# A change to a kernel

A Trainium2 kernel in raw Bass. Each change is traced through the code before it is run; then its result is given, and at the end why.

## The inputs

From the reference program:

~~~python
kernel_name = 'mk_metaformer_d1_conv_nchw256_r2_3d605d'
~~~

The reference program's inputs, by name, type and shape:

~~~text
x: float32 [16, 128, 32, 32]
L0_conv_m1_Win: float32 [2048, 1024]
L0_conv_m1_convw: float32 [1024, 1, 4]
L0_conv_m1_convb: float32 [1024]
L0_conv_m1_Wx: float32 [68, 1024]
L0_conv_m1_Wdt: float32 [1024, 64]
L0_conv_m1_bdt: float32 [1024]
L0_conv_m1_Alog: float32 [1024, 2]
L0_conv_m1_D: float32 [1024]
L0_conv_m1_Wout: float32 [1024, 1024]
L0_conv_m2_Win: float32 [2048, 1024]
L0_conv_m2_convw: float32 [1024, 1, 4]
L0_conv_m2_convb: float32 [1024]
L0_conv_m2_Wx: float32 [68, 1024]
L0_conv_m2_Wdt: float32 [1024, 64]
L0_conv_m2_bdt: float32 [1024]
L0_conv_m2_Alog: float32 [1024, 2]
L0_conv_m2_D: float32 [1024]
L0_conv_m2_Wout: float32 [1024, 1024]
L0_conv_ln1_g: float32 [1024]
L0_conv_ln1_b: float32 [1024]
L0_conv_ln2_g: float32 [1024]
L0_conv_ln2_b: float32 [1024]
L0_conv_W_mid: float32 [128, 128]
L0_conv_W_spa: float32 [1024, 1024]
L0_conv_b_spa: float32 [1024]
L0_conv_W_res: float32 [128, 128]
L0_ffn_W_gat: float32 [128, 16]
L0_ffn_att_src: float32 [4, 4]
L0_ffn_att_dst: float32 [4, 4]
L0_ffn_b_gat: float32 [16]
L0_ffn_ln_gamma: float32 [16]
L0_ffn_ln_beta: float32 [16]
L0_ffn_W1: float32 [4, 128, 256]
L0_ffn_b1: float32 [4, 256]
L0_ffn_W2: float32 [4, 256, 128]
L0_ffn_b2: float32 [4, 128]
L0_ffn_edge_index: int32 [2, 524288]
~~~

## The kernel

This version passes the check below. Parts that the changes do not touch are left out, as marked.

~~~python
from contextlib import ExitStack
import concourse.bass as bass
from concourse import mybir
ALU = mybir.AluOpType
ACT = mybir.ActivationFunctionType
AX = mybir.AxisListType
F32 = mybir.dt.float32
BF16 = mybir.dt.bfloat16
I32 = mybir.dt.int32
P = 128
LOG_P = 7
B, C, S = 16, 128, 1024
NT = B * C
KC = S // P
DTR, NST, DCONV = 64, 2, 4
XD = DTR + 2 * NST
QW = 512
NQ = NT // QW
HALF = S // QW
M = B * S
LOG_M = 14
NE = 524288
BINS = M // P
HEADS, EXP = 4, 4
H16 = HEADS * EXP
FH = 2
D2 = 256
BIG = 1e30
LOG_E, LOG_F = 19, 12
KF = 1 << LOG_F
KEY_BIAS = 1 << 30
KEY_DST = 15
KEY_EDGE = 1 << 14
LAST_KEY = 0x60000000
KEY_LAST = 14
# ... lines 36 to 38 left out
FR = 64
LOG_FR = 6
LOG_2FR = 7
FD = 48
LOG_GROUP = 5
THIRD = 21846
WIDE = 2 * FR
WINDOW = P + FR
ROW = H16 + 2 * HEADS
TR = 256
SUMS = HEADS * (EXP + 1)
OUTS = SUMS + HEADS
class Chain:
    def __init__(self, eng, sem, base=0):
        self.eng, self.sem, self.base, self.n = eng, sem, base, 0
    def mark(self, ins):
        self.n += 1
        ins.then_inc(self.sem, 1)
        return self.n
    def wait(self, mark):
        self.eng.wait_ge(self.sem, self.base + mark)
    def __call__(self, ins, wait_apart=None):
        self.n += 1
        ins.then_inc(self.sem, 1)
        if wait_apart:
            wait_apart(self.eng, (self.sem, self.base + self.n))
        else:
            self.eng.wait_ge(self.sem, self.base + self.n)
    def end(self, per):
        assert self.n == per, (self.n, per)
# ... lines 69 to 81 left out
def sides(keys, s, b, half):
    r = 1 << b
    if s > b:
        at = keys.rearrange("p (n s m b r) -> p n s m b r", s=2, m=1 << (s - b - 1), b=2, r=r)
        return [at[:, :, half, :, x, :] for x in range(2)]
    at = keys.rearrange("p (b s r) -> p b s r", b=2, s=2)
    return [at[:, x, half, :] for x in range(2)]
NI = 2 * NQ
NJ = KC * NI
SCAN_AT = 9
# ... lines 92 to 97 stand in the diff
PRE_TICKS = (2,) * 4 + (4, 5) * 6
EARLY_TICKS = (4,) * 15
# ... lines 100 to 111 left out
AHEAD = 8
RES = 8
# ... lines 114 to 116 left out
def sort_places(plan):
    stages, groups = {}, {}
    tick, turn, last = 0, 0, None
# ... lines 120 to 124 left out
    for n, (kind, _, _) in enumerate(plan):
# ... lines 126 to 139 left out
def unit_chunks(t, y):
    s, d = divmod(t - OUT_AT, KC)
    at = UNITS * d + UNITS // 3 * y
    return [4 * KC * s + u for u in range(at, at + UNITS // 3) if u < 4 * KC and 0 <= s < NI]
def program(nc, a, stop=99):
# ... lines 145 to 147 left out
    def sem(name):
        return ctx.enter_context(nc.semaphore(name))
    def first_sem(name):
        first_sems.append(stage.enter_context(nc.semaphore(name)))
        return first_sems[-1]
    with ctx:
        stage = ctx.enter_context(ExitStack())
        def sb(name, shape, dt, where=None):
            return (where or ctx).enter_context(nc.sbuf_tensor(name, shape, dt))
        def ps(name, shape, dt, where=None):
            return (where or ctx).enter_context(nc.psum_tensor(name, shape, dt))
        sorted_d, first_d, len_d, sums_d, r_d, sz_d, xt_d, v_d, tab_d = (
            scr[k] for k in ("sorted", "first", "len", "sums", "r", "sz", "xt", "v", "tab"))
        s_passed = sem("s_passed")
        def wait_apart(eng, *waits):
            for sem_, n in waits:
                eng.wait_ge(sem_, n)
            eng.sem_inc(s_passed, 1)
# ... lines 166 to 169 left out
        row_pos, b_pos, end_at = (places[:, n:n + 1] for n in range(3))
        b_over = places[0:1, 3:4]
        bin_key = sb("bin_key", [P, 4], I32)
        rounds_i = sb("rounds_i", [1, 1], I32)
# ... lines 174 to 182 stand in the diff
        stages, groups = sort_places(plan)
        turns = [n for n, step in enumerate(plan) if step[0] == TURN]
        done_at = [0]
        for kind, _, _ in plan:
# ... lines 187 to 189 left out
        def half_done(n, half):
            kind, s, _ = plan[n - 1]
            return done_at[n - 1] + (done_at[n] - done_at[n - 1]) // 2 * (half + 1) if s == LOG_F - 1 else done_at[n]
        with ExitStack() as st, nc.Block() as block:
            w = [{k: a[f"m{m}_{k}"] for k in ("WinT", "convw", "convb", "WxT", "WdtT", "bdt", "Alog", "D", "WoutT")}
# ... lines 195 to 201 stand in the diff
            gz = sb("gz", [P, 2, QW], F32, st)
# ... lines 203 to 292 left out
            s_oc = first_sem("s_oc")
# ... lines 294 to 319 left out
            s_h = first_sem("s_h")
# ... lines 321 to 326 stand in the diff
                per = KC + 1 + 2 * NST
# ... lines 328 to 334 left out
            mids_at = {(e + 1 + (n % 4 == 2), (3, 6, 3, 6)[n % 4]): n for n, e in enumerate(ends[:B])}
            outs_at = {e + 1 + (n % 4 == 2): n for n, e in enumerate(ends)}
            rests_at = {e - (n % 4 != 2): n for n, e in enumerate(ends) if n >= B}
# ... lines 338 to 343 stand in the diff
            len_row = last_keys[0:1, 0:3 * P].rearrange("x (o p) -> x o p", p=P)
# ... lines 345 to 357 left out
            def _(sp):
                def load_in(n):
                    if n < 2 * NJ:
# ... lines 361 to 364 left out
                        at = (j % KC) * P + z * S
                        sp.dma_start(w_in[:, n % WIN], w[layer(j // KC)]["WinT"].rearrange("(k p) n -> p k n", p=P)
                                     [:, :, at:at + P]).then_inc(s_win[n % WIN], 16)
                def load_out(c):
                    if c < KC * 2 * B:
                        if c >= WOUT:
                            sp.wait_ge(s_oc, c - WOUT + 1)
# ... lines 372 to 374 left out
                def load_dt(j):
                    if 0 <= j < NJ:
                        if j >= 2:
                            sp.wait_ge(s_dtm, dt_use(j - 2) + 1)
                        at = (j % KC) * P
                        sp.dma_start(w_dt[:, j % 2], w[layer(j // KC)]["WdtT"][:, at:at + P]).then_inc(s_wdt[j % 2], 16)
# ... lines 381 to 446 left out
                for t in range(STEPS):
# ... lines 448 to 524 left out
                    if t == TOK_AT - 2:
# ... lines 526 to 528 left out
                        sp.wait_ge(s_oc, 4 * KC * (NI - 2))
                        sp.dma_start(w_row[:, 0:H16], a["W_gat"]).then_inc(s_tw, 16)
# ... lines 531 to 538 left out
            def _(g):
# ... lines 540 to 546 left out
                g.affine_select(out=ident[:], in_=ident[:], compare_op=ALU.not_equal, fill=1.0, base=0,
                                pattern=[[-1, P]], channel_multiplier=1).then_inc(s_const, 1)
# ... lines 549 to 552 left out
                for x in range(3):
                    if x == 2:
                        g.wait_ge(s_rowi, 2)
                    g.indirect_dma_start(row_of[x].bitcast(I32), None,
                                         sorted_d[0:NE, :].rearrange("(r c) o -> r (c o)", c=KF),
                                         bass.IndirectOffsetOnAxis(ap=row_i[:, x:x + 1], axis=0)).then_inc(s_rows, 16)
# ... lines 559 to 571 left out
                g.wait_ge(s_oc, 4 * KC * (NI - 2))
# ... lines 573 to 578 stand in the diff
                    else:
                        g.wait_ge(s_v, b + 1)
                    g.tensor_tensor(xw[b % 3], xv[b % 2] if b < DIRECT else xo[b % 2], xw[b % 3], ALU.add).then_inc(s_add, 1)
# ... lines 582 to 587 left out
            def _(t_):
                def turn(place):
                    if place in groups:
                        n, g = groups[place]
                        old = keys[keys_in(turns[n])]
# ... lines 593 to 751 left out
            def _(s_):
                def turned(place):
                    if place in groups:
                        n, g = groups[place]
                        new = keys[1 - keys_in(turns[n])]
# ... lines 757 to 939 left out
            def _(v):
# ... lines 941 to 1040 left out
                def norm_second(n):
# ... lines 1042 to 1045 left out
                    v.tensor_scalar(sn, out_ps[:, 2 * (n % 2):2 * (n % 2) + 2].rearrange("p h n -> p (h n)"),
                                    mv[:, n % 2, 0:1], rstd[:, 0:1], ALU.subtract, ALU.mult).then_inc(s_ls, 1)
# ... lines 1048 to 1076 left out
                def table_rows(b):
                    if 0 <= b < B:
                        v.wait_ge(s_h, b + 1)
# ... lines 1080 to 1085 stand in the diff
                    if place in seconds_at:
                        norm_second(seconds_at[place])
# ... lines 1088 to 1120 left out
                v.copy_predicated(first, high, dst_i.bitcast(F32)).then_inc(s_keys, 1)
# ... lines 1122 to 1125 left out
                        if q == 1:
                            statistics(b + 2)
# ... lines 1128 to 1149 stand in the diff
                            op = v.tensor_scalar(before[:, y], firsts, bounds[:, y:y + 1], None, ALU.is_lt)
# ... lines 1151 to 1154 left out
                    if t == SEARCH + 2:
                        v.wait_ge(s_rows, 32)
                        rows_before(0)
                        v.sem_inc(s_rowi, 1)
                        rows_before(1)
                    if t == SEARCH + 3:
                        v.wait_ge(s_rows, 48)
                        rows_before(2)
                        ck(v.scalar_tensor_tensor(out=ends_f[:], in0=row_f[:], scalar=float(KF), in1=n_in[:],
                                                  op0=ALU.mult, op1=ALU.add))
# ... lines 1165 to 1171 stand in the diff
                        ends = len_row.rearrange("x o p -> x (o p)")
                        ck(v.tensor_tensor(len_f, ends[:, 2 * P:3 * P], ends[:, P:2 * P], ALU.subtract))
# ... lines 1174 to 1177 left out
                        v.sem_inc(s_rnd, 1)
# ... lines 1179 to 1187 left out
        n_last = sb("n_last", [P, BINS], F32)
# ... lines 1189 to 1199 stand in the diff
        s_fell = sem("s_fell")
# ... lines 1201 to 1205 left out
        s_turned = sem("s_turned")
        s_copied = sem("s_copied")
        s_under = sem("s_under")
        s_mw = sem("s_mw")
# ... lines 1210 to 1221 left out
        at = 3 * EXP * QW
# ... lines 1223 to 1229 left out
        two = tokens[:, at:at + 2 * BINS * HEADS].rearrange("p (x n h) -> p x n h", x=2, h=HEADS)
        at += 2 * BINS * HEADS
# ... lines 1232 to 1268 stand in the diff
            place_f = sb("place_f", [P, BINS], F32, st)
# ... lines 1270 to 1279 stand in the diff
            sink = sb("sink", [P, HEADS, F1], F32, st)
            logit = sb("logit", [P, HEADS, F1], F32, st)
# ... lines 1282 to 1285 left out
            keep_ps = ps("keep_ps", [P, 3 * QW], F32, st)
            keep = keep_ps[:, 0:SUMS * F1].rearrange("p (h e f) -> p h e f", h=HEADS, e=EXP + 1)
            add = sb("add", [P, HEADS, EXP + 1, F1], F32, st)
            run = sb("run", [P, OUTS, F1], F32, st)
            dist_f = sb("dist_f", [P, FR], F32, st)
            dist = sb("dist", [P, FR], I32, st)
# ... lines 1292 to 1314 stand in the diff
            def rounds(eng):
                return eng.value_load(rounds_i[0:1, 0:1], min_val=1, max_val=(NE + P + 2 * FD) // (2 * FD))
            def lists(eng):
# ... lines 1318 to 1325 stand in the diff
                with nc.allow_non_contiguous_dma(reason="four columns of the table"):
                    sp.dma_start(dst_n[:], tab_d[:, H16 + HEADS:ROW].rearrange("(p n) h -> p n h", p=P)).then_inc(s_mw, 16)
                sp.dma_start(row_last[:], tab_d[M - 1:M, :].partition_broadcast(P)
                             .rearrange("p o n -> p (o n)")).then_inc(s_mw, 16)
# ... lines 1330 to 1333 left out
                with nc.allow_non_contiguous_dma(reason="a number of each partition"):
                    sp.dma_start(len_d[0:1, :].rearrange("o p -> p o"), rem[:]).then_inc(s_remd, 16)
# ... lines 1336 to 1339 left out
                sp.wait_ge(s_mw, 96)
# ... lines 1341 to 1347 left out
            def _(t):
# ... lines 1349 to 1357 left out
                t.wait_ge(s_mw, 96)
                hidden(0)
                for n in range(NQ_ALL * EXP):
# ... lines 1361 to 1367 left out
                    for c in range(QW // P):
                        for f in range(FH):
                            last = t.matmul(y_ps[:, n % 2, c * P:(c + 1) * P], hid[:, n % 2, f, c * P:(c + 1) * P],
                                            w2[:, e, f, :], start=False,
                                            stop=(c == QW // P - 1 and f == FH - 1))
# ... lines 1373 to 1388 stand in the diff
                                         bass.IndirectOffsetOnAxis(ap=b_at[:, 0:1], axis=0)).then_inc(s_last, 16)
                def load_last():
                    g.indirect_dma_start(b_k[:], None, sorted_d[:, :],
                                         bass.IndirectOffsetOnAxis(ap=b_at[:, 0:1], axis=0)).then_inc(s_last, 16)
                def gather(y, n):
                    for t in range(n):
                        g.indirect_dma_start(got[:, y, t, :], None, tab_d[:, :],
                                             bass.IndirectOffsetOnAxis(ap=src_at[:, y, t:t + 1], axis=0))\
                            .then_inc(s_got[y], 16)
# ... lines 1398 to 1404 stand in the diff
                g.memset(hold0[:], 0.0)
# ... lines 1406 to 1413 left out
                g.iota(place_f[:], pattern=[[1, BINS]], base=0, channel_multiplier=0,
                       allow_small_or_imprecise_dtypes=True)
                g.memset(sums[:, 1], 0.0).then_inc(s_block, 1)
                g.memset(sums[:, 0], 0.0).then_inc(s_gc, 1)
                g.sem_inc(s_free, 1)
# ... lines 1419 to 1423 left out
                def pair(first, begin=False):
                    for y in range(2):
                        g.wait_ge(s_idx, 1)
                        g.sem_clear(s_idx)
# ... lines 1428 to 1442 left out
                wait_apart(g, (s_app, 32 * n + 32 * PAIRS + 16))
# ... lines 1444 to 1499 stand in the diff
                    for n in range(0, BINS, part):
                        mark = b_mark[:, n:n + part].bitcast(F32).unsqueeze(2).to_broadcast([P, part, FR])
# ... lines 1502 to 1504 left out
                def count_first(ck):
                    n_all = FIRST_LAST
                    node, bit, node_f, far_f, here, gone = (work[:, n * BINS:(n + 1) * BINS] for n in range(6))
# ... lines 1508 to 1514 stand in the diff
                    v.memset(list_f[:, 0:1], 0.0)
                    ck(v.tensor_scalar(b_first[:, 0:n_all], b_first[:, 0:n_all], list_at[:, 0:1], float(BINS), ALU.subtract,
# ... lines 1517 to 1524 left out
                    for b in range(LOG_LIST):
                        d = 1 << b
                        if d < n_all:
                            ck(v.tensor_scalar(list_i[:, 0:n_all], list_w, b, 1, ALU.logical_shift_right, ALU.bitwise_and))
                            ck(v.copy_predicated(list_w[:, 0:n_all - d], list_i[:, d:n_all], list_w[:, d:n_all]), wait_apart)
# ... lines 1530 to 1536 left out
                    ck(v.copy_predicated(word[0], bit, gone), wait_apart)
                    for n, b in enumerate(range(LOG_P - 1, -1, -1)):
                        d = 1 << b
                        old, new = word[n % 2], word[(n + 1) % 2]
                        v.tensor_copy(new, old)
                        ck(v.tensor_scalar(bit, old, b, 1, ALU.logical_shift_right, ALU.bitwise_and))
                        ck(v.copy_predicated(new, bit, gone), wait_apart)
                        ck(v.copy_predicated(new[:, d:BINS], bit[:, 0:BINS - d], old[:, 0:BINS - d]), wait_apart)
# ... lines 1545 to 1552 left out
                def count_more():
                    with v.Fori(0, lists(v)) as i:
# ... lines 1555 to 1557 left out
                        v.sem_inc(s_more, 1)
                        v.wait_ge(s_last, 16 * i + 32)
                        count(ck, b_k[:])
                        v.sem_clear(s_list)
# ... lines 1562 to 1568 stand in the diff
                    v.tensor_scalar(sink[:, :, 1:F1], spread(start, HEADS), -BIG, None, ALU.mult)
                    ck(v.tensor_tensor_scan(dist_f[:], one_f[:, 0:FR], follows[:], 0.0, ALU.mult, ALU.add))
                    ck(v.tensor_tensor(dist[:], dist_f[:], start, ALU.mult))
                    for b in range(LOG_FR):
                        d = 1 << b
                        ck(v.tensor_scalar(hop[:, b], dist[:], b, 1, ALU.logical_shift_right, ALU.bitwise_and), wait_apart)
                        if b + 1 < LOG_FR:
                            ck(v.copy_predicated(dist[:, 0:FR - d], hop[:, b, d:FR], dist[:, d:FR]))
                    old = first_n[:, :, 0:FR]
                    for b in range(LOG_FR - 1, -1, -1):
                        d = 1 << b
                        new = (under, fall)[b % 2][:]
                        ck(v.tensor_copy(new, old), wait_apart)
                        ck(v.copy_predicated(new[:, :, d:FR], hop[:, b, d:FR].unsqueeze(1).to_broadcast([P, HEADS, FR - d]),
                                             old[:, :, 0:FR - d]))
                        old = new
# ... lines 1585 to 1590 left out
                    for b in range(LOG_2FR):
                        d = 1 << b
                        ck(v.copy_predicated(first_n[:, :, 0:WINDOW - d], hop_n[:, b:b + 1].unsqueeze(2)
                                             .to_broadcast([P, HEADS, WINDOW - d]), first_n[:, :, d:WINDOW]), wait_apart)
                    v.wait_ge(s_turned, 1)
                    v.sem_clear(s_turned)
# ... lines 1597 to 1600 left out
                    v.tensor_tensor(under[:], logit[:, :, 1:F1], peak[:, :, 1:F1], ALU.subtract).then_inc(s_under, 1)
# ... lines 1602 to 1616 left out
                    for b in range(LOG_FR):
                        d = 1 << b
                        ck(v.copy_predicated(run[:, :, 0:FR - d], hop[:, b, d:FR].unsqueeze(1)
                                             .to_broadcast([P, OUTS, FR - d]), run[:, :, d:FR]), wait_apart)
                    ck(v.tensor_scalar(out_at[:, y], lo_at[:, y], bin_f[:, 0:1], sum_cap[:, 0:1], ALU.add, ALU.min))
                    v.sem_inc(s_packed, 1)
                    v.tensor_copy(logit[:, :, 0:1], peak[:, :, n:n + 1])
# ... lines 1624 to 1635 stand in the diff
                v.wait_ge(s_gc, 2)
                ck(v.tensor_scalar(b_mark, b_node[:], KEY_LAST, LAST_KEY, ALU.logical_shift_left, ALU.bitwise_or))
                ck(v.tensor_scalar(b_pos[:], b_pos[:], float(FIRST_LAST - FR), None, ALU.add))
                v.sem_clear(s_mch)
                def loop_rounds(ck):
# ... lines 1641 to 1647 left out
                    v.sem_inc(s_count, 1)
                def own_and_last(ck):
# ... lines 1650 to 1661 left out
                    v.sem_inc(s_pre, 1)
# ... lines 1663 to 1670 left out
                def pair(r, first):
                    ck = Chain(v, s_mch)
# ... lines 1673 to 1681 stand in the diff
                                v.sem_inc(s_rem, 1)
# ... lines 1683 to 1685 left out
                                count_more()
# ... lines 1687 to 1693 stand in the diff
                    pair(2 * i, True)
# ... lines 1695 to 1699 left out
            def _(s):
                def outcome(n):
                    if 0 <= n < NQ_ALL * EXP:
# ... lines 1703 to 1706 left out
                        s.activation(ys[:, g % SLOTS, e], y_ps[:, n % 2], ACT.Copy).then_inc(s_yc, 1)
# ... lines 1708 to 1716 left out
                s.wait_ge(s_mw, 96)
                s.wait_ge(s_gc, 2)
                def pair(i, work=(), got_before=0):
# ... lines 1720 to 1726 stand in the diff
                        s.sem_clear(s_under)
                        s.activation(add[:, :, EXP, 1:F1], under[:], ACT.Exp).then_inc(s_w, 1)
# ... lines 1729 to 1737 left out
                        s.activation(sums[:, y], run[:, :, 0:FR].rearrange("p x f -> p f x"),
                                     ACT.Copy).then_inc(s_copied, 1)
                        s.wait_ge(s_copied, 1)
                        s.sem_clear(s_copied)
                        s.sem_inc(s_block, 1)
                        s.sem_inc(s_free, 1)
# ... lines 1744 to 1767 left out
        s_ring = [sem(f"s_ring{n}") for n in range(SLOTS + AHEAD)]
        s_xg = [sem(f"s_xg{n}") for n in range(RES)]
# ... lines 1770 to 1782 stand in the diff
            out = a["out"].rearrange("b c h w -> b c (h w)")
            total = found[:, :, 0:SUMS].rearrange("p n (h e) -> p n h e", e=EXP + 1)
# ... lines 1785 to 1809 left out
            def _(sp):
# ... lines 1811 to 1818 left out
                def load_x2(q):
                    if q < NQ_ALL:
                        if q >= RES:
                            sp.wait_ge(s_fin, q - RES + 1)
                        b, h = divmod(order[q], HALF)
                        sp.dma_start(x2g[:, q % RES, :], x2_d[b][:, h * QW:(h + 1) * QW]).then_inc(s_xg[q % RES], 16)
# ... lines 1825 to 1837 left out
            def _(t):
# ... lines 1839 to 1842 left out
                for q in range(NQ_ALL):
# ... lines 1844 to 1846 left out
                    for c in range(CH):
                        n = CH * q + c
                        to = out_ps[:, q % 2, c * P:(c + 1) * P]
# ... lines 1850 to 1855 left out
            def _(s):
# ... lines 1857 to 1881 left out
            def _(v):
# ... lines 1883 to 1974 left out
def layouts(inputs):
# ... lines 1976 to 1979 left out
    got = {"x": inputs["x"], "edges": inputs[f + "edge_index"]}
# ... lines 1981 to 1986 left out
        got[k] = inputs[c + k]
# ... lines 1988 to 1990 left out
        got[k] = inputs[f + k]
# ... lines 1992 to 2005 left out
~~~

## The check

Each version is built for the chip and then run in the instruction-level simulator with its race detector on. The run must end, and the outputs must be finite and agree with the reference within bounds. A version can fail by a data race, a semaphore race, a deadlock, NaN or inf, wrong values, a read of memory that it has not written, or a refusal by the build. The simulator fills memory that was never written with NaN and refuses most reads of bytes that still belong to an earlier tile.

## Change 1, to the kernel above

~~~diff
--- before.py
+++ after.py
@@ -92,6 +92,7 @@
 OUT_AT = 18
 UNITS = 6
 SEARCH = KC * (NI - 1) + 4
+FIRST_MERGE = KC * NI + 14
 TOK_AT = KC * NI + 2
 DIRECT = B - 4
 STEPS = TOK_AT + B + 2
@@ -174,9 +175,88 @@
         lists_i = sb("lists_i", [1, 1], I32)
         key_at = sb("key_at", [P, 1], I32)
         b_at = sb("b_at", [P, 1], I32)
+        big = sb("big", [P, 3 * KC * QW], F32)
         tok_t = sb("tokens", [P, B, S], F32)
         tokens = tok_t[:].rearrange("p b n -> p (b n)")
         x2_d = scr["x2"]
+        starts = big[:, 0:2 * FR].rearrange("p (y f) -> p y f", y=2)
+        dummy = big[:, 2 * FR:4 * FR].rearrange("p (y f) -> p y f", y=2)
+        src_at = big[:, 4 * FR:6 * FR].bitcast(I32).rearrange("p (y f) -> p y f", y=2)
+        edge_k = big[:, 6 * FR:7 * FR].bitcast(I32)
+        back = big[:, 7 * FR:8 * FR]
+        one_f = big[:, 8 * FR:8 * FR + WIDE]
+        at = 8 * FR + WIDE
+        n_start, lo_cap, bin_f, n_edge, next_lo = (big[:, at + n:at + n + 1] for n in range(5))
+        lo_at = big[:, at + 5:at + 7].rearrange("p (y o) -> p y o", o=1)
+        n_start_i = big[:, at + 7:at + 9].bitcast(I32).rearrange("p (y o) -> p y o", o=1)
+        big_at = at + 16
+        def merge(v, ck, y, width, work, hop_k):
+            merge_k = [work[:, n * WIDE:(n + 1) * WIDE] for n in range(2)]
+            kept = work[:, 2 * WIDE:4 * WIDE].rearrange("p (x f) -> p x f", x=2)
+            half_k = work[:, 4 * WIDE:5 * WIDE + 1].bitcast(I32)
+            drop = work[:, 5 * WIDE + 1:6 * WIDE + 2]
+            n_drop = merge_k[0]
+            edge_f = work[:, 6 * WIDE + 2:6 * WIDE + 2 + FR]
+            node_i = work[:, 3 * WIDE:3 * WIDE + FR].bitcast(I32)
+            loop_k = work[:, 3 * WIDE + FR:4 * WIDE].bitcast(I32)
+            node_x = work[:, 0:FR + 1].bitcast(I32)
+            edge_i = work[:, WIDE:WIDE + FR].bitcast(I32)
+            v.tensor_copy(lo_at[:, y], next_lo)
+            v.memset(half_k[:, WIDE:WIDE + 1], 0)
+            v.memset(drop[:, 0:1], 0.0)
+            ck(v.tensor_scalar(node_i, back, next_lo[:, 0:1], lo_cap[:, 0:1], ALU.add, ALU.min))
+            ck(v.tensor_scalar(loop_k, node_i, KEY_DST, KEY_BIAS, ALU.logical_shift_left,
+                               ALU.bitwise_or))
+            cap = bin_key[:, 3:4].bitcast(F32)
+            for to, op in ((merge_k[0][:, 0:FR], ALU.min), (merge_k[0][:, FR:WIDE], ALU.max)):
+                last = v.scalar_tensor_tensor(out=to, in0=edge_k.bitcast(F32), scalar=cap,
+                                              in1=loop_k.bitcast(F32), op0=ALU.min, op1=op)
+            ck(last)
+            for n, b in enumerate(range(LOG_FR - 1, -1, -1)):
+                old = merge_k[n % 2][:].rearrange("p (m b r) -> p m b r", b=2, r=1 << b)
+                new = (merge_k[(n + 1) % 2][:] if b else kept[:, 0]).rearrange("p (m b r) -> p m b r", b=2, r=1 << b)
+                v.tensor_tensor(new[:, :, 0], old[:, :, 0], old[:, :, 1], ALU.min)
+                ck(v.tensor_tensor(new[:, :, 1], old[:, :, 0], old[:, :, 1], ALU.max))
+                yield
+            merged = kept[:, 0].bitcast(I32)
+            odd, next_one = (merge_k[n][:].bitcast(I32) for n in range(2))
+            ck(v.tensor_scalar(half_k[:, 0:WIDE], merged, KEY_LAST, None, ALU.logical_shift_right))
+            v.tensor_scalar(odd, half_k[:, 0:WIDE], 1, None, ALU.bitwise_and)
+            ck(v.scalar_tensor_tensor(out=next_one, in0=half_k[:, 0:WIDE], scalar=1.0, in1=half_k[:, 1:WIDE + 1],
+                                      op0=ALU.add, op1=ALU.is_equal))
+            ck(v.tensor_tensor(drop[:, 1:WIDE + 1], next_one, odd, ALU.is_gt))
+            yield
+            ck(v.tensor_tensor_scan(n_drop[:], one_f, drop[:, 0:WIDE], 0.0, ALU.mult, ALU.add))
+            kept_i = kept[:].bitcast(I32)
+            ck(v.tensor_copy(kept_i[:, 1], n_drop[:]))
+            yield
+            for b in range(LOG_FR):
+                d = 1 << b
+                ck(v.tensor_scalar(hop_k, kept_i[:, 1], b, 1, ALU.logical_shift_right, ALU.bitwise_and), wait_apart)
+                ck(v.copy_predicated(kept[:, :, 0:WIDE - d], hop_k[:, d:WIDE].unsqueeze(1)
+                                     .to_broadcast([P, 2, WIDE - d]), kept[:, :, d:WIDE]))
+                yield
+            merged = kept_i[:, 0, 0:FR]
+            v.tensor_scalar(src_at[:, y], merged, M - 1, None, ALU.bitwise_and)
+            v.tensor_scalar(node_x[:, 0:1], next_lo, float((KEY_BIAS >> KEY_DST) - 1), None, ALU.add)
+            v.tensor_scalar(node_x[:, 1:FR + 1], merged, KEY_DST, None, ALU.logical_shift_right)
+            ck(v.tensor_scalar(edge_i, merged, LOG_M, 1, ALU.logical_shift_right, ALU.bitwise_and))
+            yield
+            if width < FR:
+                v.memset(starts[:, y, width:FR], 0.0)
+            v.tensor_tensor(starts[:, y, 0:width], node_x[:, 1:width + 1], node_x[:, 0:width], ALU.subtract)
+            ck(v.tensor_copy(edge_f[:], edge_i))
+            v.tensor_scalar(dummy[:, y], edge_f[:], BIG, -BIG, ALU.mult, ALU.add)
+            v.tensor_reduce(n_start, starts[:, y, 0:width], AX.X, ALU.add)
+            ck(v.tensor_reduce(n_edge, edge_f[:, 0:width], AX.X, ALU.add))
+            v.tensor_copy(n_start_i[:, y], n_start)
+            v.tensor_tensor(next_lo, next_lo, n_start, ALU.add)
+            ck(v.tensor_tensor(row_pos[:], row_pos[:], n_edge, ALU.add))
+            ck(v.tensor_copy(key_at[:], row_pos[:]))
+            v.sem_inc(s_idx, 1)
+            yield
+        s_key = sem("s_key")
+        s_idx = sem("s_idx")
         s_const = sem("s_const")
         x_in = a["x"].rearrange("b c h w -> b c (h w)")
         plan = sort_plan()
@@ -195,7 +275,7 @@
                  for m in (1, 2)]
             keys = [tokens[:, n * KF:(n + 1) * KF] for n in range(2)]
             xT = tokens[:, 2 * KF:].rearrange("p (x k n) -> p x k n", x=2, k=KC)
-            act = sb("act", [P, 3, KC, QW], F32, st)
+            act = big[:].rearrange("p (x k n) -> p x k n", x=3, k=KC)
             w_in = sb("w_in", [P, WIN, KC, P], F32, st)
             w_out = sb("w_out", [P, WOUT, S], F32, st)
             zst = sb("zst", [P, 2, QW], F32, st)
@@ -321,6 +401,8 @@
             s_row = first_sem("s_row")
             s_tab = [first_sem(f"s_tab{n}") for n in range(4)]
             s_rnd = first_sem("s_rnd")
+            s_at = first_sem("s_at")
+            s_early = first_sem("s_early")
             s_vst = [first_sem("s_vst0"), first_sem("s_vst1")]
             def dt_use(j, b=None):
                 s, jj = divmod(j, KC)
@@ -338,6 +420,8 @@
             last_keys = keys[keys_in(len(plan))]
             spare = keys[1 - keys_in(len(plan))]
             row_of = [last_keys, spare, last_keys]
+            first_work = tokens[:, (B - 1) * S:B * S]
+            first_hop = big[:, big_at:big_at + WIDE].bitcast(I32)
             firsts = spare[:, 0:P]
             before = spare[:, P:4 * P].rearrange("p (y n) -> p y n", n=P)
             pad = spare[0:1, 4 * P:5 * P].bitcast(I32)
@@ -573,6 +657,20 @@
                 load_tokens(0)
                 load_tokens(1)
                 for b in range(B):
+                    if b == DIRECT:
+                        g.wait_ge(s_oc, 4 * KC * (NI - 1))
+                        g.wait_ge(s_at, 1)
+                        g.indirect_dma_start(edge_k, None, sorted_d[:, :],
+                                             bass.IndirectOffsetOnAxis(ap=key_at[:, 0:1], axis=0)).then_inc(s_key, 16)
+                        g.iota(back, pattern=[[-1, FR]], base=FR - 1, channel_multiplier=0,
+                               allow_small_or_imprecise_dtypes=True)
+                        g.iota(bin_f, pattern=[[0, 1]], base=0, channel_multiplier=P,
+                               allow_small_or_imprecise_dtypes=True)
+                        g.iota(next_lo, pattern=[[0, 1]], base=0, channel_multiplier=P,
+                               allow_small_or_imprecise_dtypes=True)
+                        g.iota(lo_cap, pattern=[[0, 1]], base=P, channel_multiplier=P,
+                               allow_small_or_imprecise_dtypes=True)
+                        g.memset(one_f, 1.0).then_inc(s_at, 1)
                     g.wait_ge(s_xw[b % 3], 16 * (b // 3 + 1))
                     if b < DIRECT:
                         g.wait_ge(s_xv[b % 2], 16 * (b // 2 + 1))
@@ -1080,6 +1178,9 @@
                         if b >= 4:
                             v.wait_ge(s_tab[b % 4], 16 * (b // 4))
                         v.tensor_copy(rows[:, b % 4], h_ps).then_inc(s_row, 1)
+                def early(t):
+                    if t >= FIRST_MERGE:
+                        next(first_merge, None)
                 def norms(place):
                     if place in firsts_at:
                         norm_first(firsts_at[place])
@@ -1128,22 +1229,32 @@
                 v.wait_ge(s_small, 160)
                 v.wait_ge(s_rate, 2)
                 bounds = bin_key[:].bitcast(F32)
+                first_merge = merge(v, Chain(v, s_early), 0, FR, first_work, first_hop)
                 for t in range(STEPS):
+                    if t == FIRST_MERGE:
+                        v.wait_ge(s_key, 16)
+                        v.wait_ge(s_at, 2)
                     norms((t, 0))
+                    early(t)
                     conv(t)
                     norms((t, 1))
+                    early(t)
                     tick((t, 0))
                     table_rows(t - TOK_AT - 2)
                     tokens_first(t - TOK_AT)
                     scan(t - SCAN_AT - 1, t - TOK_AT)
+                    early(t)
                     norms((t, 2))
+                    early(t)
                     tick((t, 1))
                     norms((t, 3))
+                    early(t)
                     step_size(t - SCAN_AT)
                     tick((t, 2))
                     for q in range(TICKS, max(EARLY_TICKS)):
                         tick((t, q))
                     norms((t, 4))
+                    early(t)
                     if t == SEARCH:
                         v.wait_ge(s_first, 32)
                         for y in range(3):
@@ -1165,7 +1276,7 @@
                         v.sem_inc(s_len, 1)
                         v.tensor_copy(row_pos[:], ends_f[:, 0:1])
                         ck(v.tensor_copy(b_pos[:], ends_f[:, 1:2]))
-                        v.tensor_copy(key_at[:], row_pos[:])
+                        v.tensor_copy(key_at[:], row_pos[:]).then_inc(s_at, 1)
                         v.tensor_copy(b_at[:], b_pos[:])
                     if t == SEARCH + 6:
                         v.wait_ge(s_lend, 48)
@@ -1189,11 +1300,9 @@
         dst_n = sb("dst_n", [P, BINS, HEADS], F32)
         row_last = sb("row_last", [P, ROW], F32)
         s_gc = sem("s_gc")
-        s_key = sem("s_key")
         s_last = sem("s_last")
         s_more = sem("s_more")
         s_list = sem("s_list")
-        s_idx = sem("s_idx")
         s_got = [sem("s_got0"), sem("s_got1")]
         s_mch = sem("s_mch")
         s_fall = sem("s_fall")
@@ -1232,37 +1341,16 @@
         base = tokens[:, at:at + BINS * HEADS].rearrange("p (n h) -> p n h", h=HEADS)
         with ExitStack() as st, nc.Block() as block:
             F1 = FR + 1
-            edge_k = sb("edge_k", [P, FR], I32, st)
             work = sb("work", [P, BINS // 8 * FR], F32, st)
             same = work[:].rearrange("p (n f) -> p n f", f=FR)
-            merge_k = [work[:, n * WIDE:(n + 1) * WIDE] for n in range(2)]
-            kept = work[:, 2 * WIDE:4 * WIDE].rearrange("p (x f) -> p x f", x=2)
-            half_k = work[:, 4 * WIDE:5 * WIDE + 1].bitcast(I32)
-            drop = work[:, 5 * WIDE + 1:6 * WIDE + 2]
-            n_drop = merge_k[0]
-            edge_f = work[:, 6 * WIDE + 2:6 * WIDE + 2 + FR]
-            node_x = sb("node_x", [P, FR + 1], I32, st)
             first_n = sb("first_n", [P, HEADS, WINDOW], F32, st)
-            starts = sb("starts", [P, 2, FR], F32, st)
-            dummy = sb("is_dummy", [P, 2, FR], F32, st)
-            n_start = sb("n_start", [P, 1], F32, st)
-            n_start_i = sb("n_start_i", [P, 2, 1], I32, st)
             rem = sb("rem", [P, 1], F32, st)
             rem_row = sb("rem_row", [1, P], F32, st)
             slots_f = sb("slots_f", [1, 1], F32, st)
             slots_i = sb("slots_i", [1, 1], I32, st)
             of_last = sb("of_last", [P, HEADS, EXP], F32, st)
-            back = sb("back", [P, FR], F32, st)
-            lo_cap = sb("lo_cap", [P, 1], F32, st)
             sum_at = sb("sum_at", [P, 1], F32, st)
             sum_cap = sb("sum_cap", [P, 1], F32, st)
-            bin_f = sb("bin_f", [P, 1], F32, st)
-            node_i = sb("node_i", [P, FR], I32, st)
-            loop_k = sb("loop_k", [P, FR], I32, st)
-            edge_i = sb("edge_i", [P, FR], I32, st)
-            n_edge = sb("n_edge", [P, 1], F32, st)
-            next_lo = sb("next_lo", [P, 1], F32, st)
-            lo_at = sb("lo_at", [P, 2, 1], F32, st)
             out_at = sb("out_at", [P, 2, 1], I32, st)
             b_first = sb("b_first", [P, FIRST_LAST + 1], I32, st)
             b_k = sb("b_k", [P, FR], I32, st)
@@ -1270,10 +1358,11 @@
             list_at = sb("list_at", [P, 1], F32, st)
             n_nodes = sb("n_nodes", [P, 1], F32, st)
             b_node = sb("b_node", [P, BINS], I32, st)
-            src_at = sb("src_at", [P, 2, FR], I32, st)
             follows = sb("follows", [P, FR], F32, st)
-            got = sb("got", [P, 2, FR, ROW], F32, st)
-            by_value = sb("by_value", [P, H16 + HEADS, FR], F32, st)
+            got = big[:, big_at:big_at + 2 * FR * ROW].rearrange("p (y f x) -> p y f x", f=FR, x=ROW)
+            big_at += 2 * FR * ROW
+            by_value = big[:, big_at:big_at + (H16 + HEADS) * FR].rearrange("p (x f) -> p x f", f=FR)
+            big_at += (H16 + HEADS) * FR
             hold0 = sb("hold0", [P, HEADS, F1], F32, st)
             hold1 = sb("hold1", [P, HEADS, F1], F32, st)
             a_dst = sb("a_dst", [P, HEADS, F1], F32, st)
@@ -1292,23 +1381,26 @@
             hop_ps = ps("hop_ps", [P, QW], I32, st)
             hop = hop_ps[:, 0:LOG_FR * FR].rearrange("p (b f) -> p b f", f=FR)
             b_mark = hop_ps[:, LOG_FR * FR:QW]
-            one_f = sb("one_f", [P, WIDE], F32, st)
-            hop_k = keep_ps[:, SUMS * F1:SUMS * F1 + WIDE].bitcast(I32)
             hop_n = keep_ps[:, SUMS * F1 + WIDE:SUMS * F1 + WIDE + LOG_2FR].bitcast(I32)
-            of_last_n = got[:].rearrange("p y f x -> p (y f x)")[:, 0:BINS * H16]\
+            of_last_n = got.rearrange("p y f x -> p (y f x)")[:, 0:BINS * H16]\
                 .rearrange("p (n h e) -> p n h e", h=HEADS, e=EXP)
-            sums = sb("sums", [P, 2, FR, OUTS], F32, st)
-            w1 = sb("w1", [P, EXP, D2], F32, st)
-            w2 = sb("w2", [P, EXP, FH, P], F32, st)
+            sums = big[:, big_at:big_at + 2 * FR * OUTS].rearrange("p (y f x) -> p y f x", f=FR, x=OUTS)
+            big_at += 2 * FR * OUTS
+            w1 = big[:, big_at:big_at + EXP * D2].rearrange("p (e f) -> p e f", e=EXP)
+            big_at += EXP * D2
+            w2 = big[:, big_at:big_at + EXP * FH * P].rearrange("p (e f d) -> p e f d", e=EXP, f=FH)
+            big_at += EXP * FH * P
             b1 = sb("b1", [P, EXP, FH], F32, st)
             b2 = sb("b2", [1, EXP, P], F32, st)
-            hid = sb("hid", [P, 2, FH, QW], F32, st)
+            hid = big[:, big_at:big_at + 2 * FH * QW].rearrange("p (x f n) -> p x f n", x=2, f=FH)
+            big_at += 2 * FH * QW
             hid_ps = ps("hid_ps", [P, FH, QW], F32, st)
             y_ps = ps("y_ps", [P, 2, QW], F32, st)
             add_r = add[:].rearrange("p h e f -> p (h e) f")
             keep_r = keep.rearrange("p h e f -> p (h e) f")
             def flat(x):
                 return x[:].rearrange("p h f -> p (h f)")
+            hop_k = keep_ps[:, SUMS * F1:SUMS * F1 + WIDE].bitcast(I32)
             list_w = run[:].rearrange("p x f -> p (x f)")[:, 0:FIRST_LAST].bitcast(I32)
             list_f = sums[:, 0].rearrange("p f x -> p (f x)")[:, 0:FIRST_LAST + 1]
             list_i = list_f.bitcast(I32)
@@ -1318,8 +1410,8 @@
                 return eng.value_load(lists_i[0:1, 0:1], min_val=1, max_val=NE // FR)
             @block.sync
             def _(sp):
-                sp.dma_start(w1[:], a["W1"].rearrange("e d f -> d e f")).then_inc(s_mw, 16)
-                sp.dma_start(w2[:], a["W2"].rearrange("e (f p) d -> p e f d", p=P)).then_inc(s_mw, 16)
+                sp.dma_start(w1, a["W1"].rearrange("e d f -> d e f")).then_inc(s_mw, 16)
+                sp.dma_start(w2, a["W2"].rearrange("e (f p) d -> p e f d", p=P)).then_inc(s_mw, 16)
                 with nc.allow_non_contiguous_dma(reason="small parameters, one to a partition"):
                     sp.dma_start(b1[:], a["b1"].rearrange("e (f p) -> p e f", p=P)).then_inc(s_mw, 16)
                 sp.dma_start(b2[:], a["b2"].rearrange("(o e) d -> o e d", o=1)).then_inc(s_mw, 16)
@@ -1373,16 +1465,10 @@
                     last.then_inc(s_yp, 1)
             @block.gpsimd
             def _(g):
-                g.iota(back[:], pattern=[[-1, FR]], base=FR - 1, channel_multiplier=0,
-                       allow_small_or_imprecise_dtypes=True)
-                g.iota(bin_f[:], pattern=[[0, 1]], base=0, channel_multiplier=P,
-                       allow_small_or_imprecise_dtypes=True)
-                g.iota(lo_cap[:], pattern=[[0, 1]], base=P, channel_multiplier=P,
-                       allow_small_or_imprecise_dtypes=True)
                 g.iota(sum_cap[:], pattern=[[0, 1]], base=TR - FR, channel_multiplier=TR,
                        allow_small_or_imprecise_dtypes=True).then_inc(s_gc, 1)
                 def load_keys():
-                    g.indirect_dma_start(edge_k[:], None, sorted_d[:, :],
+                    g.indirect_dma_start(edge_k, None, sorted_d[:, :],
                                          bass.IndirectOffsetOnAxis(ap=key_at[:, 0:1], axis=0)).then_inc(s_key, 16)
                 def load_first_last():
                     g.indirect_dma_start(b_first[:, 0:FIRST_LAST], None, sorted_d[:, :],
@@ -1398,7 +1484,6 @@
                 def append(y):
                     g.indirect_dma_start(sums_d[:, :], bass.IndirectOffsetOnAxis(ap=out_at[:, y, 0:1], axis=0),
                                          sums[:, y].rearrange("p f x -> p (f x)"), None).then_inc(s_app, 16)
-                load_keys()
                 load_first_last()
                 g.iota(b_node[:], pattern=[[1, BINS]], base=0, channel_multiplier=BINS)
                 g.memset(n_last[:], 0.0)
@@ -1444,56 +1529,10 @@
                 g.sem_inc(s_appended, 1)
             @block.vector
             def _(v):
-                def merge(ck, r, y, width):
+                def merged(ck, r, y, width):
                     v.wait_ge(s_key, 16 * r + 16)
-                    v.tensor_copy(lo_at[:, y], next_lo[:])
-                    v.memset(half_k[:, WIDE:WIDE + 1], 0)
-                    v.memset(drop[:, 0:1], 0.0)
-                    ck(v.tensor_scalar(node_i[:], back[:], next_lo[:, 0:1], lo_cap[:, 0:1], ALU.add, ALU.min))
-                    v.tensor_scalar(node_x[:, 0:1], next_lo[:], float((KEY_BIAS >> KEY_DST) - 1), None, ALU.add)
-                    ck(v.tensor_scalar(loop_k[:], node_i[:], KEY_DST, KEY_BIAS, ALU.logical_shift_left,
-                                       ALU.bitwise_or))
-                    cap = bin_key[:, 3:4].bitcast(F32)
-                    for to, op in ((merge_k[0][:, 0:FR], ALU.min), (merge_k[0][:, FR:WIDE], ALU.max)):
-                        last = v.scalar_tensor_tensor(out=to, in0=edge_k[:].bitcast(F32), scalar=cap,
-                                                      in1=loop_k[:].bitcast(F32), op0=ALU.min, op1=op)
-                    ck(last)
-                    for n, b in enumerate(range(LOG_FR - 1, -1, -1)):
-                        old = merge_k[n % 2][:].rearrange("p (m b r) -> p m b r", b=2, r=1 << b)
-                        new = (merge_k[(n + 1) % 2][:] if b else kept[:, 0]).rearrange("p (m b r) -> p m b r", b=2, r=1 << b)
-                        v.tensor_tensor(new[:, :, 0], old[:, :, 0], old[:, :, 1], ALU.min)
-                        ck(v.tensor_tensor(new[:, :, 1], old[:, :, 0], old[:, :, 1], ALU.max))
-                    merged = kept[:, 0].bitcast(I32)
-                    odd, next_one = (merge_k[n][:].bitcast(I32) for n in range(2))
-                    ck(v.tensor_scalar(half_k[:, 0:WIDE], merged, KEY_LAST, None, ALU.logical_shift_right))
-                    v.tensor_scalar(odd, half_k[:, 0:WIDE], 1, None, ALU.bitwise_and)
-                    ck(v.scalar_tensor_tensor(out=next_one, in0=half_k[:, 0:WIDE], scalar=1.0, in1=half_k[:, 1:WIDE + 1],
-                                              op0=ALU.add, op1=ALU.is_equal))
-                    ck(v.tensor_tensor(drop[:, 1:WIDE + 1], next_one, odd, ALU.is_gt))
-                    ck(v.tensor_tensor_scan(n_drop[:], one_f[:], drop[:, 0:WIDE], 0.0, ALU.mult, ALU.add))
-                    kept_i = kept[:].bitcast(I32)
-                    ck(v.tensor_copy(kept_i[:, 1], n_drop[:]))
-                    for b in range(LOG_FR):
-                        d = 1 << b
-                        ck(v.tensor_scalar(hop_k, kept_i[:, 1], b, 1, ALU.logical_shift_right, ALU.bitwise_and), wait_apart)
-                        ck(v.copy_predicated(kept[:, :, 0:WIDE - d], hop_k[:, d:WIDE].unsqueeze(1)
-                                             .to_broadcast([P, 2, WIDE - d]), kept[:, :, d:WIDE]))
-                    merged = kept_i[:, 0, 0:FR]
-                    v.tensor_scalar(src_at[:, y], merged, M - 1, None, ALU.bitwise_and)
-                    v.tensor_scalar(node_x[:, 1:FR + 1], merged, KEY_DST, None, ALU.logical_shift_right)
-                    ck(v.tensor_scalar(edge_i[:], merged, LOG_M, 1, ALU.logical_shift_right, ALU.bitwise_and))
-                    if width < FR:
-                        v.memset(starts[:, y, width:FR], 0.0)
-                    v.tensor_tensor(starts[:, y, 0:width], node_x[:, 1:width + 1], node_x[:, 0:width], ALU.subtract)
-                    ck(v.tensor_copy(edge_f[:], edge_i[:]))
-                    v.tensor_scalar(dummy[:, y], edge_f[:], BIG, -BIG, ALU.mult, ALU.add)
-                    v.tensor_reduce(n_start[:], starts[:, y, 0:width], AX.X, ALU.add)
-                    ck(v.tensor_reduce(n_edge[:], edge_f[:, 0:width], AX.X, ALU.add))
-                    v.tensor_copy(n_start_i[:, y], n_start[:])
-                    v.tensor_tensor(next_lo[:], next_lo[:], n_start[:], ALU.add)
-                    ck(v.tensor_tensor(row_pos[:], row_pos[:], n_edge[:], ALU.add))
-                    ck(v.tensor_copy(key_at[:], row_pos[:]))
-                    v.sem_inc(s_idx, 1)
+                    for _ in merge(v, ck, y, width, work, hop_k):
+                        pass
                 def count(ck, keys):
                     part = BINS // 8
                     key = keys.bitcast(F32).unsqueeze(1).to_broadcast([P, part, FR])
@@ -1508,7 +1547,7 @@
                     word = [work[:, n * BINS:(n + 1) * BINS].bitcast(I32) for n in (6, 7)]
                     bit, far = bit.bitcast(I32), node.bitcast(I32)
                     gone = gone.bitcast(I32)
-                    v.tensor_scalar(list_at[:], bin_f[:], float(LAST_KEY >> KEY_LAST), None, ALU.add)
+                    v.tensor_scalar(list_at[:], bin_f, float(LAST_KEY >> KEY_LAST), None, ALU.add)
                     v.memset(gone, NO_NODE)
                     ck(v.tensor_scalar(b_first[:, 0:n_all], b_first[:, 0:n_all], KEY_LAST, None, ALU.logical_shift_right))
                     v.memset(b_first[:, n_all:n_all + 1], BINS)
@@ -1562,7 +1601,7 @@
                 def spread(x, n):
                     return x.unsqueeze(1).to_broadcast([P, n, FR])
                 def compute(ck, y, n):
-                    row = by_value[:]
+                    row = by_value
                     start = starts[:, y]
                     v.tensor_scalar(hold0[:, :, 1:F1], spread(start, HEADS), -1.0, 1.0, ALU.mult, ALU.add)
                     ck(v.tensor_scalar(follows[:], start, -1.0, 1.0, ALU.mult, ALU.add))
@@ -1624,12 +1663,9 @@
                     v.tensor_copy(add_r[:, :, 0:1], run[:, 0:SUMS, n:n + 1])
                     ck(v.tensor_copy(hold1[:, :, 0:1], a_dst[:, :, n:n + 1]))
                 v.memset(keep_ps[:], 0.0)
-                v.memset(one_f[:], 1.0)
                 v.wait_ge(s_gc, 1)
                 ck = Chain(v, s_mch)
                 v.tensor_copy(out_at[:, 1], sum_cap[:])
-                ck(v.tensor_copy(next_lo[:], bin_f[:]))
-                merge(ck, 0, 0, FR)
                 v.wait_ge(s_mw, 96)
                 v.memset(first_n[:, :, P:WINDOW], 0.0)
                 ck(v.tensor_copy(first_n[:, :, 0:P].rearrange("p h n -> p n h"), dst_n[:]))
@@ -1673,9 +1709,9 @@
                     for y in range(2):
                         if first:
                             turn = r + y + 1 == 2 * PAIRS
-                            merge(ck, r + y + 1, 1 - y, FD if turn else FR)
+                            merged(ck, r + y + 1, 1 - y, FD if turn else FR)
                             if r + y + 2 == 2 * PAIRS:
-                                ck(v.scalar_tensor_tensor(out=rem[:], in0=next_lo[:], scalar=-1.0, in1=lo_cap[:],
+                                ck(v.scalar_tensor_tensor(out=rem[:], in0=next_lo, scalar=-1.0, in1=lo_cap,
                                                           op0=ALU.mult, op1=ALU.add))
                                 ck(v.tensor_tensor(rem[:], rem[:], end_at[:], ALU.add))
                                 ck(v.tensor_tensor(rem[:], rem[:], row_pos[:], ALU.subtract))
@@ -1687,7 +1723,7 @@
                             if turn:
                                 loop_rounds(ck)
                         else:
-                            merge(ck, r + y + 1, 1 - y, FD)
+                            merged(ck, r + y + 1, 1 - y, FD)
                         compute(ck, y, FR if first else FD)
                     v.sem_clear(s_mch)
                 for i in range(PAIRS):
@@ -1720,7 +1756,7 @@
                     for y in range(2):
                         mine = list(work[y]) if work else []
                         wait_apart(s, (s_got[y], 16 * FR * i + 16 * FR if work else 16 * FD * i + got_before))
-                        s.activation(by_value[:], got[:, y, :, 0:H16 + HEADS].rearrange("p f x -> p x f"), ACT.Copy).then_inc(s_turned, 1)
+                        s.activation(by_value, got[:, y, :, 0:H16 + HEADS].rearrange("p f x -> p x f"), ACT.Copy).then_inc(s_turned, 1)
                         for n in mine[0:1]:
                             expert(n)
                         s.wait_ge(s_under, 1)
@@ -1770,13 +1806,13 @@
         s_out = [sem(f"s_out{n}") for n in range(4)]
         s_four = sem("s_four")
         with ExitStack() as st, nc.Block() as block:
-            ahead = sb("ahead", [P, AHEAD - 4, EXP * QW], F32, st)
+            ahead = big[:, 0:(AHEAD - 4) * EXP * QW].rearrange("p (x n) -> p x n", n=EXP * QW)
             rings = [tokens[:, n * EXP * QW:(n + 1) * EXP * QW] for n in range(3)] + [spare_ring]
             rings += [ahead[:, n] for n in range(AHEAD - 4)]
             rings = [ys[:, g % SLOTS].rearrange("p e n -> p (e n)") for g in range(NQ_ALL - SLOTS, NQ_ALL)] + rings
             order = list(range(NQ_ALL - SLOTS, NQ_ALL)) + list(range(NQ_ALL - SLOTS))
             R = len(rings)
-            x2g = sb("x2g", [P, RES, QW], F32, st)
+            x2g = big[:, 2 * KC * QW:].rearrange("p (x n) -> p x n", n=QW)
             g_tok = sb("g_tok", [P, EXP, BINS], F32, st)
             g_ps = ps("g_ps", [P, EXP, BINS], F32, st)
             out_ps = ps("comb_ps", [P, 2, QW], F32, st)
~~~

### Trace

1. The hunks, in order.
 - Constants: `FIRST_MERGE = KC * NI + 14`.
 - Outer scope: `big` `[P, 3*KC*QW]`, views in its front, the generator `merge`, and `s_key` and `s_idx` made early.
 - First block: `act` becomes a view of `big`. New: `s_at`, `s_early`, `first_work` (tokens, last 1024 columns) and `first_hop`.
 - First block, gpsimd: at `b == DIRECT`, waits, the key gather, four iotas and a memset.
 - First block, vector: `early(t)` six times a step, waits on `s_key` and `s_at` at `FIRST_MERGE`, and `key_at` now increments `s_at`.
 - Second block: small buffers, `got`, `by_value`, `sums`, `w1`, `w2` and `hid` move into `big`. Round 0 of the merge, its key load, three iotas and the `one_f` memset go. `merged` drains the generator.
 - Third block: `ahead` and `x2g` become views of `big`.

2. Constants. NT = 16*128 = 2048, so NQ = 4, NI = 8, NJ = 64. TOK_AT = 66, SEARCH = 60, STEPS = 84, FIRST_MERGE = 78. `big` is 3*8*512 = 12288 words, 48 KiB a partition, the same bytes as the old `act`.

3. Do the views fit?
 - Front: 8*64 + 128 = 640 words, scalars at 640 to 648, `big_at` = 656. `lo_at` holds 645 and 646, `n_start_i` 647 and 648, so nothing overlaps. `first_hop` is 656 to 783.
 - Second block, ROW = 24 and OUTS = 24: `got` 3072 to 3728, `by_value` 1280 to 5008, `sums` 3072 to 8080, `w1` 1024 to 9104, `w2` 1024 to 10128, `hid` 2048 to 12176. That is below 12288.
 - Third block: `ahead` is 4*2048 = 8192 words, and `x2g` starts at 2*8*512 = 8192 with 4096 = 8*512 words. Both fit exactly.
 - Space: the first and third blocks swap 48 KiB for 48 KiB. The second drops 46 KiB of large buffers (11520 words) plus over 3 KiB of small ones, so no peak grows.

4. Can the front of `big` be overwritten, or read as `act`, while the merge state lives there? The front lies in `act[:, 0]` (words 0 to 4095). Three slots rotated over eight items put item 6 in slot 0 and item 7 in slot 1, though the indexing lines are left out. Gpsimd writes the front only after `g.wait_ge(s_oc, 4 * KC * (NI - 1))`, which is 224, the chunks of items 0 to 6. Item 7 then works in words 4096 to 8191. The existing wait of 192 for the token loads covers items 0 to 5, which would free slot 2 and not slot 0, so token buffers in slot 0 would already collide with item 6. The wait on 224 closes this as far as the printed lines go.

5. Does that wait make a cycle? By `unit_chunks`, item 6 begins its output at t = 18 + 48 = 66, and six units a step are split so that 32 chunks end by t = 71. Vector blocks on `s_key` and `s_at` only at t = 78. The other condition, `s_at` at 1, comes from the `key_at` copy, which stands in the `SEARCH + 3` branch, t = 63, and so before t = 66. Gpsimd reaches b = 12 after the add for b = 11, which `tokens_first` handles at t = 77. Nothing gpsimd needs there comes from vector at t = 78 or later, and the new code precedes its wait on `s_v` for image 12. No cycle.

6. Is `s_at` ambiguous? Vector raises it to 1 on the `key_at` copy. Gpsimd waits for 1, then raises it to 2 on `g.memset(one_f, 1.0)`. Vector waits for 2. The second increment follows the first, so each value has one source. Do the four iotas finish before the memset's increment? The Trainium skill, GPSIMD Engine Reference, says an instruction completes when all eight cores have finished it, and each core takes instructions in turn. The iotas are therefore complete too. The gather waits on `s_at` before it reads `key_at`, and `v.wait_ge(s_key, 16)` stands before the merge reads `edge_k`.

7. How far does the generator get? Yields: six sort levels (b = 5 to 0), one after `drop`, one after `kept_i[:, 1]`, six hops, one after `edge_i`, one at the end, 16 in all. The first min/max pair is the level of distance 64, so seven levels cover WIDE = 128. Six calls a step give 6 after t = 78, 12 after t = 79, and the sixteenth is the fourth call of t = 80. `s_idx` is raised there, and further calls return None harmlessly.

8. Is `first_work` free from t = 78 to 80? It is tokens words 15360 to 16383, the last two k planes of `xT` slot 1, and image 15 of `tokens`. The last input projection, j = 63, lies near t = 63, and conv consumes it well before 78. In the other direction, image b is taken at `tokens_first(t - TOK_AT)`, so image 15 comes at t = 81, after the merge ended in t = 80 on the same engine. Could another engine write `tokens[:, 15]` without waiting for vector's step 81? The lines that write it are left out. The printed order puts vector's `tokens_first(15)` after the last merge read, and no printed line contradicts that order.

9. Aliases inside `work`.
 - `node_i` and `loop_k` occupy `kept[:, 1]`. The two `scalar_tensor_tensor` reads end at `ck(last)` before `kept_i[:, 1]` is written.
 - `node_x` lies on `merge_k[0]`, which is also `n_drop`. Its write of column 0 moved after the hops, past the `ck` that reads `n_drop`, and still precedes the `next_lo` update.
 - `edge_i` lies on `next_one`, whose reader was waited for.
 - The largest offset is 6*128 + 2 + 64 = 834, below 1024.
 - Every word read is written first: `drop[:, 0:1]` and `half_k[:, WIDE]` by memsets, the rest by the ops. Other vector work between yields carries its own chain, and `s_early` belongs to this one alone.

10. Operand legality. `first_hop` is an int32 SBUF mask in place of a PSUM one, used by `tensor_scalar` and `copy_predicated`. All operands start at partition 0, so the quadrant hazard of the Trainium skill's VectorE page does not arise. Starts are word aligned.

11. Second block counts. The first block leaves `s_idx` at 1 and `s_key` at 16. Gpsimd's `pair` waits for 1 and clears it, then loads the next keys; `merged` with r = 1 waits for 32, which is the second load. The next increment of `s_idx` follows that load, so it follows the clear. Removing the `load_keys()` call matches removing round 0. `next_lo` starts from an iota of P times the partition, the same as `bin_f`. `bin_f`, `lo_cap`, `back` and `one_f` persist since nothing later is laid over words 0 to 655 in that block.

12. Does the early gather into `got` meet another user? `of_last_n` shares those bytes as before. `hop_k` is now built after `keep_ps` and before `merged` uses it. `Chain(v, s_mch)` with fewer marks stays consistent, since its waits count from its own n and `sem_clear(s_mch)` follows.

13. Is a DMA into `big` still open when the third block refills it? Key loads number one plus the `s_idx` waits, and each is waited for by a merge, so `edge_k` is quiet. `sums` had scoped storage whose end already required completed appends, and gpsimd's `wait_apart` on `s_app` with the extra 16 covers the last one.

14. Weighing. No definite fault appears. The riskiest new access is the merge's use of tokens image 15 and of `act` slot 0 during the first block. The latter is closed by `g.wait_ge(s_oc, 4 * KC * (NI - 1))`, the former by the generator ending in step 80, ahead of `tokens_first(15)` in step 81. The remaining risk is a race through the unseen writer of image 15 or unseen users of slot 0. The forecast is that the version passes.

Verdict before the run: it passes the check (chance of passing: 77 in 100).

### Result

The version passed the check. It also gave the right result on a Trainium2 chip.

## Why change 1 passed

A near version was refused by the build:

~~~text
AssertionError: ran out of SBUF while allocating tensor sums (dt.float32[128, 2, 64, 24]); need 12288B, have 2848B (base=226496, top=229344)
  line 2039, in kernel: program(nc, aps)
  line 1387, in program: sums = sb("sums", [P, 2, FR, OUTS], F32, st)
  line 157, in sb: return (where or ctx).enter_context(nc.sbuf_tensor(name, shape, dt))
~~~

From that version to this one:

~~~diff
--- before.py
+++ after.py
@@ -1385,5 +1385,6 @@
             of_last_n = got.rearrange("p y f x -> p (y f x)")[:, 0:BINS * H16]\
                 .rearrange("p (n h e) -> p n h e", h=HEADS, e=EXP)
-            sums = sb("sums", [P, 2, FR, OUTS], F32, st)
+            sums = big[:, big_at:big_at + 2 * FR * OUTS].rearrange("p (y f x) -> p y f x", f=FR, x=OUTS)
+            big_at += 2 * FR * OUTS
             w1 = big[:, big_at:big_at + EXP * D2].rearrange("p (e f) -> p e f", e=EXP)
             big_at += EXP * D2
@@ -1812,5 +1813,5 @@
             order = list(range(NQ_ALL - SLOTS, NQ_ALL)) + list(range(NQ_ALL - SLOTS))
             R = len(rings)
-            x2g = sb("x2g", [P, RES, QW], F32, st)
+            x2g = big[:, 2 * KC * QW:].rearrange("p (x n) -> p x n", n=QW)
             g_tok = sb("g_tok", [P, EXP, BINS], F32, st)
             g_ps = ps("g_ps", [P, EXP, BINS], F32, st)
~~~

The place most easily broken is SBUF space. `big` holds 3*8*512 = 12288 words a partition (49152 bytes) in the outer scope, so it stays allocated in the second block, where `act` used to be gone. That block must give the bytes back.

The large buffers carved from `big` there are `got` 3072 words, `by_value` 1280, `sums` 3072, `w1` 1024, `w2` 1024 and `hid` 2048: 11520 words, 46080 bytes. From `big_at` = 656 they end at 12176, inside 12288. The small buffers that lose their own allocation hold 906 words, 3624 bytes. The total is 49704 bytes, 552 more than `big` costs, before any padding.

The line that keeps this is `sums = big[:, big_at:big_at + 2 * FR * OUTS]...`. The near version allocated `sums` with `sb(...)`. Its message reports 12288 bytes needed and 2848 left (229344 - 226496), 9440 short. The rule comes from the message: all live buffers must end below `top`.

The other risk is early use of `act`'s bytes. `g.wait_ge(s_oc, 4 * KC * (NI - 1))`, 224, precedes the writes to the front of `big`. That this frees them depends on left-out indexing of `act`. The passing run reported no race.

The trace in hindsight. The forecast was right. Step 3 decided the space question.

Its "46 KiB of large buffers (11520 words)" is false: 11520 words are 46080 bytes, 45 KiB. Its "over 3 KiB" of small ones is 3624 bytes. The conclusion survives, by 552 bytes before padding.

Steps 4 and 8 rest on left-out lines: the slot rotation, the last projection and the writer of image 15. The deadlock argument in step 5, the separate chains in step 9 and the load count in step 13 also lean partly on lines not printed. The passing run reports no race or hang there, and the chip gave the right result. Steps 6 and 7 recount correctly, 16 yields ending at the fourth call of t = 80.

To carry over. When a block's scoped buffer moves to the outer scope so that state can outlive the block, add up in bytes what every later block now carries and what each carves from it, because one buffer left with its own allocation can exceed the SBUF limit.
